# A change to a kernel

A Trainium2 kernel in raw Bass. Each change is traced through the code before it is run; then its result is given, and at the end why.

## The inputs

From the reference program:

~~~python
kernel_name = 'mk_cond_resid_d2_seqx_r4_5b225a'
~~~

The reference program's inputs, by name, type and shape:

~~~text
x: float32 [2, 1024, 256]
cond_1024: float32 [2, 256]
L0_cond_base_layer: float32 [256, 256]
L0_cond_w1: float32 [256, 256]
L0_cond_b1: float32 [256]
L0_cond_w2: float32 [256, 4096]
L0_cond_b2: float32 [4096]
L0_cond_ln_g: float32 [256]
L0_cond_ln_b: float32 [256]
L1_cond_Wx: float32 [256, 256]
L1_cond_Wh: float32 [256, 256]
L1_cond_b: float32 [256]
~~~

## The kernel

This version passes the check below. Parts that the changes do not touch are left out, as marked.

~~~python
from contextlib import ExitStack
import numpy as np
import concourse.bass as bass
from concourse import mybir
F32, F16 = mybir.dt.float32, mybir.dt.float16
ACT, ALU = mybir.ActivationFunctionType, mybir.AluOpType
P = 128
NB = 2
T = 1024
D = 256
NM = D // P
RANK = 8
COLS = NM * NB
BLOCK = 32
HALF = BLOCK // 2
NBLOCK = T // BLOCK
SCALE = 256.0
LN_EPS = 1e-5
A, B = 0, 1
def cond_recurrence(nc, x, cond, base, w1, b1, w2, b2, ln_g, ln_b, wx, wh, b, out):
    ctx = ExitStack()
    with ctx:
        def sb(name, shape, dt=F32):
            return ctx.enter_context(nc.sbuf_tensor(name, shape, dt))
        def pb(name, shape, dt=F32):
            return ctx.enter_context(nc.psum_tensor(name, shape, dt))
        def sem(name):
            return ctx.enter_context(nc.semaphore(name))
        ident = sb("ident", [P, P])
        ident16 = sb("ident16", [P, P], F16)
        wh_f = sb("wh_f", [P, NM, D])
        wx_f = sb("wx_f", [P, NM, D])
# ... lines 33 to 35 left out
        wh_s = sb("wh_s", [P, 2, NM, D], F16)
        wx_s = sb("wx_s", [P, 2, NM, D], F16)
        base_s = sb("base_s", [P, 2, NM, D], F16)
        lay_s = sb("lay_s", [P, 2, NB, NM, D], F16)
# ... lines 40 to 44 left out
        cond_r = sb("cond_r", [NB, D])
        cond_n = sb("cond_n", [NB, D])
        cond_c = sb("cond_c", [P, COLS])
        stats = sb("stats", [NB, 6])
        mv = sb("mv", [NB, 2])
        veps = sb("veps", [NB, 1])
        rstd = sb("rstd", [NB, 2])
        warm = sb("warm", [NB, 1])
        vec_r = sb("vec_r", [3 * NM, P])
        vec_c = sb("vec_c", [P, 3, NM])
        ae = sb("ae", [P, NM, NB])
# ... lines 56 to 63 stand in the diff
        xa_s = sb("xa_s", [NB * 4 * RANK, 2, NB, BLOCK], F16)
        x_in = sb("x_in", [P, P])
        x_f = sb("x_f", [P, BLOCK, NM, NB])
        x_s = sb("x_s", [P, 2, NM, NB, BLOCK], F16)
        y_new = sb("y_new", [P, BLOCK, NM, NB])
        y_cur = sb("y_cur", [P, BLOCK, NM, NB])
        y_s = sb("y_s", [P, 2, BLOCK, NM, NB], F16)
        h_f = sb("h_f", [P, BLOCK, COLS])
        h_pre = sb("h_pre", [P, 2, NM, NB], F16)
        h_rnd = sb("h_rnd", [P, 2, NM, NB], F16)
        h_lo = sb("h_lo", [P, 2, NM, NB], F16)
        o_sum = sb("o_sum", [P, HALF * COLS])
        o_row = sb("o_row", [HALF * COLS, P])
        acc = [pb(f"acc{par}", [P, 512]) for par in range(2)]
        pre = [pb(f"pre{half}", [P, NM, 512]) for half in range(2)]
        p_w = pb("p_w", [P, 512])
        p_f = pb("p_f", [P, 512])
        s_cond, s_vec, s_w1, s_b2, s_base = sem("s_cond"), sem("s_vec"), sem("s_w1"), sem("s_b2"), sem("s_base")
        s_w2 = [sem(f"s_w2_{n}") for n in range(4 * NM)]
        s_wh, s_wx, s_b, s_bw = sem("s_wh"), sem("s_wx"), sem("s_b"), sem("s_bw")
        s_ident = sem("s_ident")
        s_ones = sem("s_ones")
        s_hi = sem("s_hi")
        s_split = sem("s_split")
# ... lines 88 to 95 left out
        s_hmm = sem("s_hmm")
        s_hid = sem("s_hid")
        s_hidhi = sem("s_hidhi")
        s_w2hi = sem("s_w2hi")
        s_w2lo = sem("s_w2lo")
        s_abcol = sem("s_abcol")
# ... lines 102 to 108 stand in the diff
        s_xahi = sem("s_xahi")
        s_xas = sem("s_xas")
        s_layhi = sem("s_layhi")
        s_layer = sem("s_layer")
        s_link = sem("s_link")
        s_sum = [sem("s_sumA"), sem("s_sumB")]
        s_presum = [sem("s_presumA"), sem("s_presumB")]
        s_hpre = [sem("s_hpreA"), sem("s_hpreB")]
        s_hrnd = [sem("s_hrndA"), sem("s_hrndB")]
        s_hf = [sem("s_hfA"), sem("s_hfB")]
# ... lines 119 to 124 stand in the diff
        s_xturn = sem("s_xturn")
        s_xsplit = sem("s_xsplit")
        s_ymm = sem("s_ymm")
        s_ysplit = sem("s_ysplit")
        s_osum = sem("s_osum")
        s_oturn = sem("s_oturn")
        s_orow = sem("s_orow")
        s_store = sem("s_store")
        s_ofree = sem("s_ofree")
        s_own = sem("s_own")
        W2_PIECES = [(q, k) for q in range(4) for k in range(NM)]
        def tile_of_ab(q):
            return slice(q * P * RANK, (q + 1) * P * RANK)
        x_rows = x.rearrange("b t (m p) -> t m b p", p=P)
        out_rows = out.rearrange("b t (m p) -> t m b p", p=P)
        cols = lambda ap: ap.rearrange("p t m b -> p (t m b)")
        def take(eng, s, n):
            eng.wait_ge(s, n)
            eng.sem_clear(s)
        PARTS = [(0, 0), (1, 0), (0, 1), (1, 1)]
        LAYER = [(bb, mo, ki, pw, px) for bb in range(NB) for mo in range(NM) for ki in range(NM) for pw, px in PARTS]
        PRODUCTS = [(mo, None, 0, 0) for mo in range(NM)] + [(mo, ki, pw, py) for mo in range(NM) for ki in range(NM)
# ... lines 147 to 152 stand in the diff
            return slice(at, at + COLS)
        block = ctx.enter_context(nc.Block())
        @block.sync
        def _(sync):
            def load_w2(n):
                q, k = W2_PIECES[n]
# ... lines 159 to 171 stand in the diff
            sync.wait_ge(s_xfree, 1)
            sync.dma_start(x_in[:, :], x_rows[BLOCK:2 * BLOCK]).then_inc(s_xload, 16)
            sync.sem_inc(s_ofree, 1)
            def store(q, t0, more=True):
                sync.wait_ge(s_orow, q + 1)
                sync.dma_start(out_rows[t0], o_row[:, :]).then_inc(s_store, 16)
                sync.wait_ge(s_store, (q + 1) * 16)
                if more:
                    sync.sem_inc(s_ofree, 1)
            with sync.Fori(0, NBLOCK - 2) as i:
                sync.wait_ge(s_xfree, i + 2)
                sync.dma_start(x_in[:, :], x_rows[bass.ds((i + 2) * BLOCK, BLOCK)]).then_inc(s_xload, 16)
                for half in range(2):
                    store(i * 2 + half, bass.ds(i * BLOCK + half * HALF, HALF))
            for q in range(2 * (NBLOCK - 2), 2 * NBLOCK):
                store(q, slice(q * HALF, (q + 1) * HALF), more=q < 2 * NBLOCK - 1)
        @block.gpsimd
        def _(pool):
            nc.gpsimd.memset(ident[:, :], 0.0).then_inc(s_ident, 1)
# ... lines 191 to 203 stand in the diff
            pool.wait_ge(s_b, 16)
            step(1, nc.gpsimd.tensor_scalar(b_row[:, :], b_row[:, :], SCALE, None, ALU.mult))
            step(2, nc.gpsimd.tensor_copy(b_parts[:, 0, :], b_row[:, :]))
            step(3, nc.gpsimd.tensor_sub(b_rest[:, :], b_row[:, :], b_parts[:, 0, :]))
            step(4, nc.gpsimd.tensor_copy(b_parts[:, 1, :], b_rest[:, :]))
            step(5, nc.gpsimd.tensor_sub(b_parts[:, 2, :], b_rest[:, :], b_parts[:, 1, :]))
            pool.wait_ge(s_ones, 2)
# ... lines 211 to 221 stand in the diff
                for bb, mo, ki, pw, px in todo:
                    last = nc.tensor.matmul(py[:, mo, bb, :], lay_s[:, pw, bb, ki, mo * P:(mo + 1) * P],
                                            x_s[:, px, ki, bb, :], start=(bb, mo, ki, pw, px) == LAYER[0],
                                            stop=True, skip_group_check=True)
                return last
            def input_products(half, todo):
                t = slice(half * HALF, (half + 1) * HALF)
                for mo, ki, pw, py in todo:
                    dst = pre[half][:, mo, 0:HALF * NB]
                    out_channels = slice(mo * P, (mo + 1) * P)
                    if ki is None:
                        last = nc.tensor.matmul(dst, b_w[:, out_channels], ones[:, :], start=True, stop=True,
                                                skip_group_check=True)
                    else:
                        last = nc.tensor.matmul(dst, wx_s[:, pw, ki, out_channels], y_s[:, py, t, ki, :],
                                                start=False, stop=True, skip_group_check=True)
# ... lines 238 to 243 stand in the diff
            def chain_step(half, u, last=False):
                par = u % 2
                full = acc[par][:, z_cols(half, u)].rearrange("p (m b) -> p m b", b=NB)
                def onto(dst, pw, mo, ki, h):
                    return nc.tensor.matmul(dst, wh_s[:, pw, ki, mo * P:(mo + 1) * P], h[:, par, ki, :],
                                            start=False, stop=True, skip_group_check=True)
                for ki in range(NM):
                    pe.wait_ge(s_hpre[half], NM * u + ki + 1)
                    for mo in range(NM):
                        for pw in range(2):
                            onto(full[:, mo, :], pw, mo, ki, h_pre)
                if not last:
                    pe.wait_ge(s_hrnd[half], u + 1)
                    for mo in range(NM):
                        for ki in range(NM):
                            done = onto(pre[half][:, mo, u * NB:(u + 1) * NB], 0, mo, ki, h_rnd)
                        done.then_inc(s_presum[half], 1)
                pe.wait_ge(s_hlo[half], u + 1)
                for mo, ki in TILES:
# ... lines 263 to 272 stand in the diff
                    if 0 <= fill < 3 and not (last and half == B):
                        if fill == 0 and half == B:
# ... lines 275 to 280 stand in the diff
                    if u == 6 and not first:
                        clear_states(1 - half)
                    if u == 7 and not first:
                        pe.sem_clear(s_hlo[1 - half])
                    if half == A and not last:
                        if u == 5:
                            turn_x()
                        if u == LAYERS + 1:
                            take(pe, s_xsplit, 1)
                        if LAYERS < u <= LAYERS + 5:
                            product = layer_products(share(LAYER, 7, u - LAYERS - 1))
                        if u == LAYERS + 5:
                            product.then_inc(s_ymm, 1)
# ... lines 294 to 297 left out
            pe.wait_ge(s_vec, 48)
            nc.tensor.transpose(p_w[:, 64:64 + 3 * NM], vec_r[:, :], ident[0:3 * NM, 0:3 * NM]).then_inc(s_turn0, 1)
            pe.wait_ge(s_norm, 1)
            for k in range(NM):
                last = nc.tensor.transpose(acc[0][:, k * NB:(k + 1) * NB], cond_n[:, k * P:(k + 1) * P],
                                           ident[0:NB, 0:NB])
            last.then_inc(s_turn0, 1)
            pe.wait_ge(s_ae, 1)
            pe.wait_ge(s_w1, 16)
            for mo in range(NM):
                for k in range(NM):
# ... lines 309 to 315 stand in the diff
                for pw, ready in ((0, s_w2hi), (1, s_w2lo)):
                    pe.wait_ge(ready, n + 1)
                    for r in range(RANK):
                        c = 64 + (q * RANK + r) * 2 * NB
# ... lines 320 to 326 stand in the diff
                    q = 2 * side + k
                    done = nc.tensor.matmul(pre[A][0:NB * 4 * RANK, bank, k * P:(k + 1) * P],
                                            ab_st[:, q].rearrange("p b s r -> p (b s r)"), ident16[:, :],
# ... lines 330 to 337 stand in the diff
                    for pw, px in PARTS:
# ... lines 339 to 362 stand in the diff
                                               xa_s[:, px, :, :].rearrange("p b t -> p (b t)"),
                                               start=False, stop=True, skip_group_check=True)
            product.then_inc(s_ymm, 1)
            for par in range(2):
                nc.tensor.matmul(acc[par][:, 0:HALF * COLS], ident16[:, :], ident16[:, 0:HALF * COLS], start=True,
                                 stop=True, skip_group_check=True)
            pe.wait_ge(s_abts, 2)
# ... lines 370 to 386 stand in the diff
                half_steps(A)
# ... lines 388 to 394 stand in the diff
                nc.scalar.activation(h_pre[:, n % 2, m, :], src, func, scale=scale).then_inc(s_hpre[(n // HALF) % 2], 1)
            def give_h(n, src, func, scale, rounded=True, final=False):
                half = (n // HALF) % 2
                if not final:
                    nc.scalar.activation(p_f[:, 0:COLS], src, func, scale=scale).then_inc(s_hf[half], 1)
                if rounded:
# ... lines 401 to 420 stand in the diff
            def w2_high(n):
                q, k = W2_PIECES[n]
                act.wait_ge(s_w2[n], 16)
                nc.scalar.copy(w2_s[:, 0, k, tile_of_ab(q)], w2_f[:, k, tile_of_ab(q)]).then_inc(s_w2hi, 1)
            for n in range(3):
                w2_high(n)
            act.wait_ge(s_hmm, 1)
            act.wait_ge(s_vecc, 1)
            for m in range(NM):
                for dst in (hid_s[:, m, 0, :], hid[:, m, :]):
                    last = nc.scalar.activation(dst, p_w[:, 256 + m * NB:256 + (m + 1) * NB], ACT.Gelu, bias=vec_c[:, 2, m:m + 1])
            last.then_inc(s_hidhi, 1)
            def high(dst, src, s):
                act.wait_ge(s, 16)
                nc.scalar.activation(dst[:, 0].rearrange("p k n -> p (k n)"),
                                     src[:, :, :].rearrange("p k n -> p (k n)"), ACT.Copy,
# ... lines 437 to 458 stand in the diff
                half_block(A)
            half_block(B)
            half_block(A)
            half_block(B, last=True)
# ... lines 463 to 470 stand in the diff
            def split_x_low():
                dve.wait_ge(s_own, 1)
                nc.vector.tensor_sub(x_s[:, 1], px, x_s[:, 0]).then_inc(s_xsplit, 1)
            def finish_y():
                take(dve, s_ymm, 1)
                py = p_w[:, P:2 * P].rearrange("p (m b t) -> p t m b", m=NM, b=NB)
                nc.vector.scalar_tensor_tensor(y_new[:, :, :, :], x_f[:, :, :, :], 2.0, py,
                                               ALU.mult, ALU.add).then_inc(s_own, 1)
            def split_y_high():
                dve.wait_ge(s_own, 2)
                nc.vector.tensor_copy(cols(y_s[:, 0]), cols(y_new[:, :, :, :])).then_inc(s_own, 1)
            def split_y_low():
                take(dve, s_own, 3)
                nc.vector.tensor_sub(cols(y_s[:, 1]), cols(y_new[:, :, :, :]), cols(y_s[:, 0])).then_inc(s_ysplit, 1)
            def keep_y():
                nc.vector.tensor_copy(cols(y_cur[:, :, :, :]), cols(y_new[:, :, :, :])).then_inc(s_own, 1)
                take(dve, s_own, 1)
            def sum_out(half):
# ... lines 489 to 497 stand in the diff
                at = half * (HALF // 2) * COLS
                full = acc[par][:, at:at + (HALF // 2) * COLS].rearrange("p (t m b) -> p t m b", m=NM, b=NB)
                nc.vector.tensor_copy(full, early).then_inc(s_seed[par], 1)
            def chain_step(half, u):
                par = u % 2
                dve.wait_ge(s_hf[half], u + 1)
# ... lines 504 to 517 stand in the diff
                            sum_out(1 - half)
                        if u == 1:
                            dve.sem_clear(s_hf[1 - half])
                            dve.sem_clear(s_hkeep[1 - half])
                        if u == 2 and half == A:
                            keep_y()
                        if u == 3:
                            row_out()
                    if SEED - 1 <= u < SEED + 1 and not (last and half == B):
                        if u == SEED - 1:
                            take(dve, s_fill, 1)
                        dve.wait_ge(s_hkeep[half], u + 1)
                        seed(1 - half, (u - 1) % 2)
                    if half == B and not last and u == 0:
                        split_y_low()
                    if half == B or last:
                        continue
                    if u == 6:
                        keep_x()
                    if u == 7:
                        split_x_high()
                    if u == LAYERS:
                        split_x_low()
                    if u == LAYERS + 6:
# ... lines 542 to 552 stand in the diff
            linked(nc.vector.tensor_scalar(veps[:, :], mv[:, 1:2], LN_EPS, None, ALU.add))
            dve.sem_inc(s_var, 1)
            dve.wait_ge(s_sqrt, 1)
            linked(nc.vector.reciprocal(rstd[:, 0:1], rstd[:, 1:2]))
            linked(nc.vector.tensor_scalar(rstd[:, 1:2], rstd[:, 0:1], rstd[:, 0:1], veps[:, 0:1], ALU.mult, ALU.mult))
            linked(nc.vector.tensor_scalar(rstd[:, 1:2], rstd[:, 1:2], -0.5, 1.5, ALU.mult, ALU.add))
            linked(nc.vector.tensor_mul(rstd[:, 0:1], rstd[:, 0:1], rstd[:, 1:2]))
            nc.vector.tensor_scalar(cond_n[:, :], cond_r[:, :], mv[:, 0:1], rstd[:, 0:1],
                                    ALU.subtract, ALU.mult).then_inc(s_norm, 1)
            dve.wait_ge(s_turn0, 1)
            nc.vector.tensor_copy(cond_c[:, :], p_w[:, 0:COLS]).then_inc(s_condc, 1)
            nc.vector.tensor_copy(vec_c[:, :, :].rearrange("p v m -> p (v m)"),
                                  p_w[:, 64:64 + 3 * NM]).then_inc(s_vecc, 1)
            dve.wait_ge(s_vecc, 1)
            dve.wait_ge(s_turn0, 2)
            for k in range(NM):
                last = nc.vector.tensor_scalar(ae[:, k, :], acc[0][:, k * NB:(k + 1) * NB], vec_c[:, 0, k:k + 1],
                                               vec_c[:, 1, k:k + 1], ALU.mult, ALU.add)
            last.then_inc(s_ae, 1)
            def w2_low(n):
                q, k = W2_PIECES[n]
                dve.wait_ge(s_w2hi, n + 1)
                nc.vector.tensor_sub(w2_s[:, 1, k, tile_of_ab(q)], w2_f[:, k, tile_of_ab(q)],
# ... lines 576 to 606 stand in the diff
                st = ab_st[:, q].rearrange("p q b s r -> p (q b) s r")
# ... lines 608 to 633 stand in the diff
                half_steps(A)
            half_steps(B)
            half_steps(A, last=True)
# ... lines 637 to 643 stand in the diff
    from concourse.bass_utils import run_bass_kernel_spmd
    ins = dict(x=x, cond=cond_1024, base=L0_cond_base_layer, w1=L0_cond_w1, b1=L0_cond_b1, w2=L0_cond_w2,
               b2=L0_cond_b2, ln_g=L0_cond_ln_g, ln_b=L0_cond_ln_b, wx=L1_cond_Wx, wh=L1_cond_Wh, b=L1_cond_b)
    nc = bacc.Bacc("TRN2", target_bir_lowering=False, num_devices=1)
    arrays, args = {}, {}
# ... lines 649 to 652 left out
    args["out"] = nc.dram_tensor("out_dram", (NB, T, D), F32, kind="ExternalOutput").ap()
# ... lines 654 to 656 left out
~~~

## The check

Each version is built for the chip and then run in the instruction-level simulator with its race detector on. The run must end, and the outputs must be finite and agree with the reference within bounds. A version can fail by a data race, a semaphore race, a deadlock, NaN or inf, wrong values, a read of memory that it has not written, or a refusal by the build. The simulator fills memory that was never written with NaN and refuses most reads of bytes that still belong to an earlier tile.

## Change 1, to the kernel above

~~~diff
--- before.py
+++ after.py
@@ -56,8 +56,7 @@
         hid = sb("hid", [P, NM, NB])
         hid_s = sb("hid_s", [P, NM, 2, NB], F16)
         w2_s = sb("w2_s", [P, 2, NM, 2 * D * RANK], F16)
-        ab_sum = sb("ab_sum", [P, 4, RANK, NB])
-        b2_c = sb("b2_c", [P, 4, RANK])
+        b2_q = sb("b2_q", [4, P * RANK])
         ab_f = sb("ab_f", [P, 4, NB, RANK])
         ab_st = sb("ab_st", [P, 4, NB, 4, RANK], F16)
         ab_t = sb("ab_t", [NB * 4 * RANK, 4, P], F16)
@@ -102,7 +101,6 @@
         s_abst = sem("s_abst")
         s_abt = sem("s_abt")
         s_abts = sem("s_abts")
-        s_lmm = sem("s_lmm")
         s_basehi = sem("s_basehi")
         s_baselo = sem("s_baselo")
         s_xa = sem("s_xa")
@@ -119,6 +117,9 @@
         s_hlo = [sem("s_hloA"), sem("s_hloB")]
         s_hkeep = [sem("s_hkeepA"), sem("s_hkeepB")]
         s_fill = sem("s_fill")
+        s_b2turn, s_b2seed = sem("s_b2turn"), sem("s_b2seed")
+        s_xhi0, s_yhi0, s_ylo0, s_yrest = sem("s_xhi0"), sem("s_yhi0"), sem("s_ylo0"), sem("s_yrest")
+        s_laysum = sem("s_laysum")
         s_seed = [sem("s_seed0"), sem("s_seed1")]
         s_xload = sem("s_xload")
         s_xfree = sem("s_xfree")
@@ -147,6 +148,7 @@
                                                              for pw, py in PARTS]
         INPUT = sorted(PRODUCTS, key=lambda product: product[0])
         TILES = [(mo, ki) for mo in range(NM) for ki in range(NM)]
+        BASE = [(bb, c, pw) for bb in range(NB) for c in range(2 * NM) for pw in range(2)]
         FILL, FIRST_FILL, LAYERS, SEED = 2, 6, 8, 10
         def z_cols(half, u):
             at = (half * (HALF // 2) + u // 2) * COLS
@@ -159,13 +161,11 @@
                 sync.dma_start(w2_f[:, k, tile_of_ab(q)], w2[k * P:(k + 1) * P, tile_of_ab(q)]).then_inc(s_w2[n], 16)
             sync.dma_start(cond_r[:, :], cond).then_inc(s_cond, 16)
             load_w2(0)
-            for n, v in enumerate((ln_g, ln_b, b1)):
-                sync.dma_start(vec_r[n * NM:(n + 1) * NM, :], v.rearrange("(m p) -> m p", p=P)).then_inc(s_vec, 16)
             sync.dma_start(w1_f[:, :, :], w1.rearrange("(k p) n -> p k n", p=P)).then_inc(s_w1, 16)
-            load_w2(1)
-            sync.dma_start(x_in[:, :], x_rows[0:BLOCK]).then_inc(s_xload, 16)
-            for n in range(2, len(W2_PIECES)):
+            for n in range(1, len(W2_PIECES)):
                 load_w2(n)
+                if n == 3:
+                    sync.dma_start(x_in[:, :], x_rows[0:BLOCK]).then_inc(s_xload, 16)
             sync.dma_start(base_f[:, :, :], base.rearrange("(k p) n -> p k n", p=P)).then_inc(s_base, 16)
             sync.dma_start(wh_f[:, :, :], wh.rearrange("(k p) n -> p k n", p=P)).then_inc(s_wh, 16)
             sync.dma_start(wx_f[:, :, :], wx.rearrange("(k p) n -> p k n", p=P)).then_inc(s_wx, 16)
@@ -191,13 +191,13 @@
             nc.gpsimd.memset(ident16[:, :], 0.0).then_inc(s_ident, 1)
             nc.gpsimd.memset(ones[:, :], 1.0).then_inc(s_ones, 1)
             nc.gpsimd.memset(b_w[:, :], 0.0).then_inc(s_ones, 1)
-            nc.gpsimd.memset(xa_s[:, :, :, :], 0.0).then_inc(s_ones, 1)
+            nc.gpsimd.memset(ab_st[:, :, :, :, :], 0.0).then_inc(s_ones, 1)
             pool.wait_ge(s_ident, 2)
             for e in (ident, ident16):
                 nc.gpsimd.affine_select(out=e[:, :], in_=e[:, :], compare_op=ALU.not_equal, fill=1.0,
                                         base=0, pattern=[[-1, P]], channel_multiplier=1).then_inc(s_ident, 1)
             pool.dma_start(b_row[:, :], b.rearrange("(a n) -> a n", a=1)).then_inc(s_b, 16)
-            pool.dma_start(b2_c[:, :, :], b2.rearrange("(q p r) -> p q r", q=4, r=RANK)).then_inc(s_b2, 16)
+            pool.dma_start(b2_q[:, :], b2.rearrange("(q n) -> q n", q=4)).then_inc(s_b2, 16)
             def step(n, ins):
                 ins.then_inc(s_bparts, 1)
                 pool.wait_ge(s_bparts, n)
@@ -211,11 +211,15 @@
             pool.dma_start(b_w[0:3, :], b_parts[0:1, :, :]).then_inc(s_bw, 16)
         @block.tensor
         def _(pe):
+            turned = [0]
             def turn_x():
-                take(pe, s_xload, 16)
+                turned[0] += 1
+                pe.wait_ge(s_xload, 16 * turned[0])
                 nc.tensor.transpose(p_w[:, 0:P], x_in[:, :], ident[:, :]).then_inc(s_xturn, 1)
-            def turn_out():
-                take(pe, s_osum, 1)
+            def turn_out(last=False):
+                pe.wait_ge(s_osum, 1)
+                if not last:
+                    pe.sem_clear(s_osum)
                 nc.tensor.transpose(p_w[0:HALF * COLS, 0:P], o_sum[:, :], ident[:, :]).then_inc(s_oturn, 1)
             def layer_products(todo):
                 py = p_w[:, P:2 * P].rearrange("p (m b t) -> p m b t", m=NM, b=NB)
@@ -238,6 +242,18 @@
                 return last
             def share(todo, n, k):
                 return todo[k * n:(k + 1) * n]
+            def base_products(todo):
+                for bb, c, pw in todo:
+                    cols_c = slice(c * P, (c + 1) * P)
+                    last = nc.tensor.matmul(pre[B][:, bb, cols_c], ident16[:, :],
+                                            base_s[:, pw].rearrange("p k n -> p (k n)")[:, cols_c],
+                                            start=(bb, c, pw) == BASE[0], stop=True, skip_group_check=True)
+                return last
+            def state_products(todo, h):
+                for pw, mo, ki in todo:
+                    last = nc.tensor.matmul(pre[A][:, mo, 0:NB], wh_s[:, pw, ki, mo * P:(mo + 1) * P], h[:, 0, ki, :],
+                                            start=False, stop=True, skip_group_check=True)
+                return last
             def clear_states(half):
                 pe.sem_clear(s_hpre[half])
                 pe.sem_clear(s_hrnd[half])
@@ -263,10 +279,17 @@
                     done = onto(full[:, mo, :], 0, mo, ki, h_lo)
                 done.then_inc(s_sum[half], 1)
             def half_steps(half, first=False, last=False):
-                for u in range(HALF):
-                    if u >= SEED and u < SEED + 2 and not (last and half == B):
-                        take(pe, s_seed[u % 2], 1)
+                for u in range(1 if first else 0, HALF):
+                    seeded = (SEED <= u < SEED + 2 and not (last and half == B)) or (first and u < 3)
+                    if seeded:
+                        pe.wait_ge(s_seed[u % 2], 1)
                     chain_step(half, u, last=last and half == B and u == HALF - 1)
+                    if seeded:
+                        pe.sem_clear(s_seed[u % 2])
+                    if first and u < 3:
+                        summed = base_products(BASE[7 + 3 * u:10 + 3 * u])
+                        if u == 2:
+                            summed.then_inc(s_laysum, 1)
                     if u == 1 and not first:
                         turn_out()
                     fill = u - (FIRST_FILL if first else FILL)
@@ -275,6 +298,7 @@
                             take(pe, s_ysplit, 1)
                         if first and fill == 0:
                             pe.wait_ge(s_layer, 2 * NB)
+                            pe.wait_ge(s_yrest, 1)
                         filled = input_products(1 - half, share(INPUT, 6, fill))
                         if fill == 2:
                             filled.then_inc(s_fill, 1)
@@ -309,7 +333,15 @@
                     last = nc.tensor.matmul(p_w[:, 256 + mo * NB:256 + (mo + 1) * NB], w1_f[:, k, mo * P:(mo + 1) * P],
                                             ae[:, k, :], start=k == 0, stop=k == NM - 1)
             last.then_inc(s_hmm, 1)
+            pe.wait_ge(s_b2, 16)
+            for r in range(RANK):
+                nc.tensor.transpose(acc[1][:, 64 + 4 * r:64 + 4 * (r + 1)],
+                                    b2_q[:, :].rearrange("q (p r) -> q r p", r=RANK)[:, r, :], ident[0:4, 0:4])
+            pe.wait_ge(s_ones, 3)
+            nc.tensor.matmul(acc[0][:, 64:64 + P], ident16[:, :], ab_st[:, 0:2].rearrange("p q b s r -> p (q b s r)"),
+                             start=True, stop=True, skip_group_check=True).then_inc(s_b2turn, 1)
             pe.wait_ge(s_hid, 1)
+            pe.wait_ge(s_b2seed, 1)
             for n, (q, k) in enumerate(W2_PIECES):
                 if n == 2:
                     turn_x()
@@ -320,7 +352,7 @@
                         w = w2_s[:, pw, k, tile_of_ab(q)].rearrange("p (d r) -> p r d", r=RANK)
                         last = nc.tensor.matmul(acc[0][:, c:c + 2 * NB], w[:, r, :],
                                                 hid_s[:, k].rearrange("p s b -> p (s b)"),
-                                                start=n == 0 and pw == 0 and r == 0, stop=True, skip_group_check=True)
+                                                start=False, stop=True, skip_group_check=True)
             last.then_inc(s_abcol, 1)
             def turn_ab(side, bank):
                 for k in range(NM):
@@ -330,8 +362,7 @@
                                             start=k == 0, stop=True, skip_group_check=True)
                 done.then_inc(s_abt, 1)
             py = p_w[:, P:2 * P].rearrange("p (m c) -> p m c", m=NM)
-            take(pe, s_xsplit, 1)
-            pe.wait_ge(s_basehi, 1)
+            pe.wait_ge(s_xsplit, 1)
             pe.wait_ge(s_baselo, 1)
             for mo in range(NM):
                 for ki in range(NM):
@@ -339,24 +370,22 @@
                         nc.tensor.matmul(py[:, mo, :], base_s[:, pw, ki, mo * P:(mo + 1) * P],
                                          x_s[:, px, ki, :, :].rearrange("p b t -> p (b t)"),
                                          start=mo + ki + pw + px == 0, stop=True, skip_group_check=True)
-            for bb in range(NB):
-                for pw in range(2):
-                    nc.tensor.matmul(pre[B][:, bb, :], ident16[:, :], base_s[:, pw].rearrange("p k n -> p (k n)"),
-                                     start=pw == 0, stop=True, skip_group_check=True)
             pe.wait_ge(s_abst, 1)
             turn_ab(1, 0)
             pe.wait_ge(s_abst, 2)
-            for ki in range(NM):
-                for px in range(2):
-                    xa = nc.tensor.matmul(acc[1][0:NB * 4 * RANK, 0:NB * BLOCK],
-                                          ab_st[:, ki].rearrange("p b s r -> p (b s r)"),
-                                          x_s[:, px, ki, :, :].rearrange("p b t -> p (b t)"),
-                                          start=ki + px == 0, stop=True, skip_group_check=True)
+            for bb in range(NB):
+                rows = slice(bb * 4 * RANK, (bb + 1) * 4 * RANK)
+                for ki in range(NM):
+                    for px in range(2):
+                        xa = nc.tensor.matmul(acc[1][rows, bb * BLOCK:(bb + 1) * BLOCK],
+                                              ab_st[:, ki, bb].rearrange("p s r -> p (s r)"), x_s[:, px, ki, bb, :],
+                                              start=ki + px == 0, stop=True, skip_group_check=True)
             xa.then_inc(s_xa, 1)
             turn_ab(0, 1)
+            base_products(BASE[0:4])
+            pe.sem_clear(s_xsplit)
             pe.wait_ge(s_abts, 1)
-            pe.wait_ge(s_xas, NB)
-            pe.wait_ge(s_ones, 3)
+            pe.wait_ge(s_xas, 1)
             for mo in range(NM):
                 for px in range(2):
                     product = nc.tensor.matmul(py[:, mo, :], ab_t[:, 2 + mo, :],
@@ -370,17 +399,27 @@
             for bb in range(NB):
                 rows = slice(bb * 4 * RANK, (bb + 1) * 4 * RANK)
                 for k in range(NM):
-                    layer = nc.tensor.matmul(pre[B][:, bb, k * D:(k + 1) * D], ab_t[rows, k, :],
-                                             ab_t[rows, 2:4, :].rearrange("p k d -> p (k d)"), start=False, stop=True,
-                                             skip_group_check=True)
-                layer.then_inc(s_lmm, 1)
-            take(pe, s_ysplit, 1)
-            pe.wait_ge(s_split, 1)
+                    nc.tensor.matmul(pre[B][:, bb, k * D:(k + 1) * D], ab_t[rows, k, :],
+                                     ab_t[rows, 2:4, :].rearrange("p k d -> p (k d)"), start=bb == 1 and k == 0,
+                                     stop=True, skip_group_check=True)
             pe.wait_ge(s_bw, 16)
-            input_products(A, INPUT).then_inc(s_fill, 1)
-            for par in range(2):
-                take(pe, s_seed[par], 1)
-            pe.wait_ge(s_split, 2)
+            input_products(A, [product for product in INPUT if product[1] is None])
+            pe.wait_ge(s_hi, 2)
+            pe.wait_ge(s_hpre[A], NM)
+            state_products([(0, mo, ki) for mo, ki in TILES], h_pre)
+            pe.wait_ge(s_hlo[A], 1)
+            state_products([(0, mo, ki) for mo, ki in TILES], h_lo)
+            pe.wait_ge(s_split, 3)
+            state_products([(1, mo, 0) for mo in range(NM)], h_pre)
+            pe.wait_ge(s_yhi0, 1)
+            input_products(A, [product for product in INPUT if product[1] is not None and product[3] == 0])
+            pe.wait_ge(s_ylo0, 1)
+            input_products(A, [product for product in INPUT if product[1] is not None and product[3] == 1])
+            pe.wait_ge(s_split, 4)
+            for mo in range(NM):
+                state_products([(1, mo, 1)], h_pre).then_inc(s_presum[A], 1)
+            base_products(BASE[4:8]).then_inc(s_laysum, 1)
+            base_products(BASE[8:10])
             half_steps(A, first=True)
             for _ in range(NBLOCK - 2):
                 half_steps(B)
@@ -388,7 +427,7 @@
             half_steps(B)
             half_steps(A, last=True)
             half_steps(B, last=True)
-            turn_out()
+            turn_out(last=True)
         @block.scalar
         def _(act):
             def give_pre(n, m, src, func, scale):
@@ -401,20 +440,41 @@
                     nc.scalar.activation(h_rnd[:, n % 2].rearrange("p m b -> p (m b)"), src, func,
                                          scale=scale).then_inc(s_hrnd[half], 1)
                 nc.scalar.activation(h_f[:, (n - 1) % BLOCK, :], src, func, scale=scale).then_inc(s_hkeep[half], 1)
+            def layer_high(bb, k):
+                act.wait_ge(s_laysum, bb + 1)
+                nc.scalar.copy(lay_s[:, 0, bb, k, :], pre[B][:, bb, k * D:(k + 1) * D]).then_inc(s_layhi, 1)
+            def first_step():
+                act.wait_ge(s_seed[0], 1)
+                for m in range(NM):
+                    give_pre(1, m, pre[A][:, m, 0:NB], ACT.Tanh, 1.0 / SCALE)
+                src = pre[A][:, :, 0:NB]
+                nc.scalar.activation(p_f[:, 0:COLS].rearrange("p (m b) -> p m b", b=NB), src, ACT.Tanh,
+                                     scale=1.0 / SCALE).then_inc(s_hf[A], 1)
+                nc.scalar.activation(h_f[:, 0, :].rearrange("p (m b) -> p m b", b=NB), src, ACT.Tanh,
+                                     scale=1.0 / SCALE).then_inc(s_hkeep[A], 1)
+                nc.scalar.activation(h_rnd[:, 1], src, ACT.Tanh, scale=1.0 / SCALE).then_inc(s_hrnd[A], 1)
             def half_block(half, first=False, last=False):
-                for u in range(HALF):
+                for u in range(1 if first else 0, HALF):
                     final = last and u == HALF - 1
                     n = half * HALF + u + 1
                     if not final:
                         for m in range(NM):
                             act.wait_ge(s_presum[half], NM * u + m + 1)
                             give_pre(n, m, pre[half][:, m, u * NB:(u + 1) * NB], ACT.Tanh, 1.0 / SCALE)
-                    act.wait_ge(s_sum[half], u + 1)
+                    act.wait_ge(s_sum[half], u if first else u + 1)
                     give_h(n, acc[u % 2][:, z_cols(half, u)], ACT.Tanh, 1.0 / SCALE,
                            rounded=not (last and u >= HALF - 2), final=final)
                     if u == 1 and not first:
                         act.sem_clear(s_presum[1 - half])
                         act.sem_clear(s_sum[1 - half])
+                    if first and u <= 2 * NB:
+                        layer_high((u - 1) // NM, (u - 1) % NM)
+                    if first and u == 6:
+                        act.wait_ge(s_yrest, 1)
+                        nc.scalar.copy(y_cur[:, :, :, :].rearrange("p t m b -> p (t m b)"),
+                                       y_new[:, :, :, :].rearrange("p t m b -> p (t m b)"))
+            for n, v in enumerate((ln_g, ln_b, b1)):
+                act.dma_start(vec_r[n * NM:(n + 1) * NM, :], v.rearrange("(m p) -> m p", p=P)).then_inc(s_vec, 16)
             act.wait_ge(s_var, 1)
             nc.scalar.activation(rstd[:, 1:2], veps[:, :], ACT.Sqrt).then_inc(s_sqrt, 1)
             nc.scalar.activation(warm[:, :], veps[:, :], ACT.Gelu)
@@ -437,22 +497,24 @@
                                      scale=SCALE).then_inc(s_hi, 1)
             for n in range(3, len(W2_PIECES)):
                 w2_high(n)
+                if n == 5:
+                    act.wait_ge(s_xturn, 1)
+                    nc.scalar.copy(cols(x_f[:, :, :, :]), p_w[:, 0:P]).then_inc(s_xfree, 1)
+                    nc.scalar.copy(x_s[:, 0], p_w[:, 0:P].rearrange("p (t m b) -> p m b t", m=NM, b=NB)).then_inc(s_xhi0, 1)
             act.wait_ge(s_base, 16)
             nc.scalar.copy(base_s[:, 0].rearrange("p k n -> p (k n)"),
                            base_f[:, :, :].rearrange("p k n -> p (k n)")).then_inc(s_basehi, 1)
-            high(wx_s, wx_f, s_wx)
-            high(wh_s, wh_f, s_wh)
             act.wait_ge(s_condc, 1)
             for m in range(NM):
                 give_pre(0, m, cond_c[:, m * NB:(m + 1) * NB], ACT.Copy, 1.0)
             give_h(0, cond_c[:, :], ACT.Copy, 1.0)
+            high(wx_s, wx_f, s_wx)
+            high(wh_s, wh_f, s_wh)
             for n, side in enumerate((1, 0)):
                 act.wait_ge(s_abt, n + 1)
                 nc.scalar.copy(ab_t[:, 2 * side:2 * side + 2, :].rearrange("p q d -> p (q d)"),
                                pre[A][0:NB * 4 * RANK, n, 0:NM * P]).then_inc(s_abts, 1)
-            for bb in range(NB):
-                act.wait_ge(s_lmm, bb + 1)
-                nc.scalar.copy(lay_s[:, 0, bb].rearrange("p k n -> p (k n)"), pre[B][:, bb, :]).then_inc(s_layhi, 1)
+            first_step()
             half_block(A, first=True)
             for _ in range(NBLOCK - 2):
                 half_block(B)
@@ -463,8 +525,10 @@
         @block.vector
         def _(dve):
             px = p_w[:, 0:P].rearrange("p (t m b) -> p m b t", m=NM, b=NB)
+            turned = [1]
             def keep_x():
-                take(dve, s_xturn, 1)
+                turned[0] += 1
+                dve.wait_ge(s_xturn, turned[0])
                 nc.vector.tensor_copy(cols(x_f[:, :, :, :]), p_w[:, 0:P]).then_inc(s_xfree, 1)
             def split_x_high():
                 nc.vector.tensor_copy(x_s[:, 0], px).then_inc(s_own, 1)
@@ -489,9 +553,12 @@
                 steps = slice(half * HALF, (half + 1) * HALF)
                 nc.vector.tensor_add(o_sum[:, :], cols(y_cur[:, steps]),
                                      h_f[:, steps, :].rearrange("p t c -> p (t c)")).then_inc(s_osum, 1)
-            def row_out():
-                take(dve, s_oturn, 1)
-                take(dve, s_ofree, 1)
+            def row_out(last=False):
+                dve.wait_ge(s_oturn, 1)
+                dve.wait_ge(s_ofree, 1)
+                if not last:
+                    dve.sem_clear(s_oturn)
+                    dve.sem_clear(s_ofree)
                 nc.vector.tensor_copy(o_row[:, :], p_w[0:HALF * COLS, 0:P]).then_inc(s_orow, 1)
             def seed(half, par):
                 early = pre[half][:, :, 0:HALF * NB].rearrange("p m (t q b) -> p t q m b", q=2, b=NB)[:, :, par]
@@ -504,14 +571,18 @@
                 nc.vector.tensor_sub(h_lo[:, par].rearrange("p m b -> p (m b)"), p_f[:, 0:COLS],
                                      h_pre[:, par].rearrange("p m b -> p (m b)")).then_inc(s_hlo[half], 1)
             def layer_low(bb, k):
-                dve.wait_ge(s_layhi, bb + 1)
+                dve.wait_ge(s_layhi, NM * (bb + 1))
                 nc.vector.tensor_sub(lay_s[:, 1, bb, k, :], pre[B][:, bb, k * D:(k + 1) * D],
                                      lay_s[:, 0, bb, k, :]).then_inc(s_layer, 1)
             def half_steps(half, first=False, last=False):
-                for u in range(HALF):
+                for u in range(1 if first else 0, HALF):
                     chain_step(half, u)
-                    if first and u < 2 * NB:
-                        layer_low(u // NM, u % NM)
+                    if first and u == 1:
+                        y_high0(B)
+                        dve.wait_ge(s_yhi0, 2)
+                        y_low0(B, s_yrest)
+                    if first and 2 <= u < 2 + 2 * NB:
+                        layer_low((u - 2) // NM, (u - 2) % NM)
                     if not first:
                         if u == 0:
                             dve.wait_ge(s_hkeep[half], 1)
@@ -542,11 +613,22 @@
                         finish_y()
                     if u == LAYERS + 7:
                         split_y_high()
+            def y_new0(half):
+                t = slice(half * HALF, (half + 1) * HALF)
+                py = p_w[:, P:2 * P].rearrange("p (m b t) -> p t m b", m=NM, b=NB)
+                return nc.vector.scalar_tensor_tensor(y_new[:, t], x_f[:, t], 2.0, py[:, t], ALU.mult, ALU.add)
+            def y_high0(half):
+                t = slice(half * HALF, (half + 1) * HALF)
+                nc.vector.tensor_copy(cols(y_s[:, 0, t]), cols(y_new[:, t])).then_inc(s_yhi0, 1)
+            def y_low0(half, done):
+                t = slice(half * HALF, (half + 1) * HALF)
+                nc.vector.tensor_sub(cols(y_s[:, 1, t]), cols(y_new[:, t]), cols(y_s[:, 0, t])).then_inc(done, 1)
             count = [0]
             def linked(ins):
                 count[0] += 1
                 ins.then_inc(s_link, 1)
                 dve.wait_ge(s_link, count[0])
+            nc.vector.memset(acc[1][0:NB * 4 * RANK, 0:NB * BLOCK], 0.0)
             dve.wait_ge(s_cond, 16)
             linked(nc.vector.bn_stats(stats[:, :], cond_r[:, :]))
             linked(nc.vector.bn_aggr(mv[:, :], stats[:, :]))
@@ -576,31 +658,32 @@
                                      w2_s[:, 0, k, tile_of_ab(q)]).then_inc(s_w2lo, 1)
             for n in range(2):
                 w2_low(n)
+            dve.wait_ge(s_b2turn, 1)
+            pab = acc[0][:, 64:64 + 4 * RANK * 2 * NB].rearrange("p (c s b) -> p s b c", s=2, b=NB)
+            b2_c = acc[1][:, 64:64 + 4 * RANK].rearrange("p (r q) -> p q r", q=4)
+            for bb in range(NB):
+                seeded = nc.vector.tensor_copy(pab[:, 1, bb].rearrange("p (q r) -> p q r", r=RANK), b2_c)
+            seeded.then_inc(s_b2seed, 1)
             dve.wait_ge(s_hidhi, 1)
             nc.vector.tensor_sub(hid_s[:, :, 1, :], hid[:, :, :], hid_s[:, :, 0, :]).then_inc(s_hid, 1)
-            def low(dst, src, n):
-                dve.wait_ge(s_hi, n + 1)
-                nc.vector.scalar_tensor_tensor(
-                    dst[:, 1].rearrange("p k n -> p (k n)"), src[:, :, :].rearrange("p k n -> p (k n)"), SCALE,
-                    dst[:, 0].rearrange("p k n -> p (k n)"), ALU.mult, ALU.subtract).then_inc(s_split, 1)
+            def low(dst, src, k, n):
+                dve.wait_ge(s_hi, n)
+                nc.vector.scalar_tensor_tensor(dst[:, 1, k, :], src[:, k, :], SCALE, dst[:, 0, k, :],
+                                               ALU.mult, ALU.subtract).then_inc(s_split, 1)
             for n in range(2, len(W2_PIECES)):
                 w2_low(n)
-                if n == 4:
-                    keep_x()
-                    split_x_high()
-                    split_x_low()
+                if n == 5:
+                    dve.wait_ge(s_xhi0, 1)
+                    nc.vector.tensor_sub(x_s[:, 1], px, x_s[:, 0]).then_inc(s_xsplit, 1)
             dve.wait_ge(s_basehi, 1)
             nc.vector.tensor_sub(base_s[:, 1].rearrange("p k n -> p (k n)"), base_f[:, :, :].rearrange("p k n -> p (k n)"),
                                  base_s[:, 0].rearrange("p k n -> p (k n)")).then_inc(s_baselo, 1)
-            dve.wait_ge(s_b2, 16)
+            chain_step(A, 0)
+            low(wx_s, wx_f, 0, 1)
             dve.wait_ge(s_abcol, 1)
-            pab = acc[0][:, 64:64 + 4 * RANK * 2 * NB].rearrange("p (c s b) -> p s c b", s=2, b=NB)
-            linked(nc.vector.tensor_add(ab_sum[:, :, :, :].rearrange("p q r b -> p (q r) b"), pab[:, 1],
-                                        b2_c[:, :, :].rearrange("p q r -> p (q r)").unsqueeze(2)
-                                        .broadcast_to([P, 4 * RANK, NB])))
             for bb in range(NB):
-                last = nc.vector.tensor_add(ab_f[:, :, bb, :], ab_sum[:, :, :, bb],
-                                            pab[:, 0, :, bb].rearrange("p (q r) -> p q r", r=RANK))
+                last = nc.vector.tensor_reduce(ab_f[:, :, bb, :], pab[:, :, bb].rearrange("p s (q r) -> p q r s", r=RANK),
+                                               mybir.AxisListType.X, ALU.add)
             linked(last)
             for side, hi, lo in ((1, slice(0, 4, 2), slice(1, 4, 2)), (0, slice(0, 2), slice(2, 4))):
                 q = slice(2 * side, 2 * side + 2)
@@ -608,26 +691,24 @@
                 full = ab_f[:, q].rearrange("p q b r -> p (q b) r").unsqueeze(2).broadcast_to([P, 2 * NB, 2, RANK])
                 linked(nc.vector.tensor_copy(st[:, :, hi, :], full))
                 nc.vector.tensor_sub(st[:, :, lo, :], full, st[:, :, hi, :]).then_inc(s_abst, 1)
-            def rows_of(bb):
-                return slice(bb * 4 * RANK, (bb + 1) * 4 * RANK)
-            dve.wait_ge(s_ones, 3)
+            low(wx_s, wx_f, 1, 1)
             dve.wait_ge(s_xa, 1)
-            for bb in range(NB):
-                nc.vector.tensor_copy(xa_s[rows_of(bb), 0, bb, :],
-                                      acc[1][rows_of(bb), bb * BLOCK:(bb + 1) * BLOCK]).then_inc(s_xahi, 1)
-            for bb in range(NB):
-                dve.wait_ge(s_xahi, bb + 1)
-                nc.vector.tensor_sub(xa_s[rows_of(bb), 1, bb, :], acc[1][rows_of(bb), bb * BLOCK:(bb + 1) * BLOCK],
-                                     xa_s[rows_of(bb), 0, bb, :]).then_inc(s_xas, 1)
-            low(wx_s, wx_f, 0)
-            finish_y()
-            split_y_high()
-            split_y_low()
-            low(wh_s, wh_f, 1)
-            take(dve, s_fill, 1)
-            for par in range(2):
+            xa = acc[1][0:NB * 4 * RANK, 0:NB * BLOCK].rearrange("p (b t) -> p b t", b=NB)
+            linked(nc.vector.tensor_copy(xa_s[:, 0], xa))
+            nc.vector.tensor_sub(xa_s[:, 1], xa, xa_s[:, 0]).then_inc(s_xas, 1)
+            low(wh_s, wh_f, 0, 2)
+            dve.wait_ge(s_ymm, 1)
+            linked(y_new0(A))
+            y_high0(A)
+            dve.wait_ge(s_yhi0, 1)
+            y_low0(A, s_ylo0)
+            low(wh_s, wh_f, 1, 2)
+            y_new0(B).then_inc(s_link, 1)
+            dve.sem_clear(s_ymm)
+            dve.wait_ge(s_presum[A], NM)
+            for par in (1, 0):
                 seed(A, par)
-            keep_y()
+            dve.wait_ge(s_link, count[0] + 1)
             half_steps(A, first=True)
             for _ in range(NBLOCK - 2):
                 half_steps(B)
@@ -637,7 +718,7 @@
             half_steps(B, last=True)
             dve.wait_ge(s_hkeep[A], 1)
             sum_out(B)
-            row_out()
+            row_out(last=True)
 def kernel(x, cond_1024, L0_cond_base_layer, L0_cond_w1, L0_cond_b1, L0_cond_w2, L0_cond_b2, L0_cond_ln_g,
            L0_cond_ln_b, L1_cond_Wx, L1_cond_Wh, L1_cond_b):
     import concourse.bacc as bacc
~~~

### Trace

1. Hunks in order.
 - Buffers: `ab_sum`, `b2_c` go; `b2_q` [4, 1024] arrives. `s_lmm` goes; `s_b2turn`, `s_b2seed`, `s_xhi0`, `s_yhi0`, `s_ylo0`, `s_yrest`, `s_laysum` arrive.
 - `BASE`: 16 products for `pre[B]`.
 - Sync: `vec_r` loads move to the ScalarE queue; the x load follows `load_w2(3)`.
 - Pool: the third memset on `s_ones` is `ab_st` instead of `xa_s`; b2 loads as rows.
 - PE: counted `s_xload`, late clears, `base_products`, `state_products`, b2 transposes into `acc[1]`, a zero matmul in `acc[0]`, per-batch xa, step 0 in `pre[A]`, loop from u = 1.
 - ACT: `layer_high`, `first_step`, x copies, y_cur copy.
 - DVE: `acc[1]` memset, b2 seed, `tensor_reduce`, half-wise y, per-k `low`, seeds in order (1, 0).

2. Does `b2_q` hold the old layout? Old: index q·1024 + p·8 + r. New row q, view `q (p r) -> q r p`, slice r gives [4,128]; the transpose yields [128,4] at columns 64+4r, and `"p (r q) -> p q r"` reads it back. Same element. PE waits `s_b2` 16. Space grows by about 4 KB per partition beside large w2 buffers that are far below the limit.

3. Is the `acc[0]` seed kept? The zero matmul writes columns 64:192 (2·2·4·8 = 128 zero columns) with start=True, so the bits are set there. DVE waits `s_b2turn`, writes the s=1 plane, then `s_b2seed`; PE waits it and every w2 matmul has start=False. By the Trainium skill's PSUM page a VectorE write leaves the bits alone, so the products add to b2. `tensor_reduce` over s then sums hi, lo and b2 once. Its view is [P,4,8,2] into [P,4,8]; shapes fit.

4. Who orders `ab_st`? The Pool memset is third on `s_ones`; PE waits 3 and reads; DVE writes only after `s_b2turn`. `xa_s` lost its memset: `linked(nc.vector.tensor_copy(xa_s[:, 0], xa))` and the subtraction cover all 64 rows and both batches.

5. Off-diagonal xa: DVE memsets `acc[1][0:64, 0:64]` before the statistics, and PE reaches `acc[1]` after `s_norm` and `s_ae`. The b2 transposes touch 64:96 only. The xa matmuls write rows 0:32 columns 0:32 and rows 32:64 columns 32:64; each start clears bits in its own quadrant, never data. Zeros survive.

6. Initial x path. PE `turn_x` at n=2 waits 16; ACT after `w2_high(5)` waits `s_xturn` 1, copies x_f then x_s high, giving `s_xhi0`; DVE at n=5 waits it before reading p_w, so no two readers collide. PE writes py after `s_xsplit`. A cycle? PE at n=2 needs the load, `s_hid` and w2 lows 1 and 2, all given before DVE's n=5. None. Counts: `turned` 2 on PE waits 32, DVE waits `s_xturn` 2; the reload waits `s_xfree`, so counts advance one at a time to 512.

7. `pre[B]`. BASE[0:4] is bank 0, c=0,1; BASE[0] clears bank 0. Layer bb=0: k=0 adds on columns 0:256, k=1 finds clear bits and overwrites 256:512. bb=1, k=0 starts bank 1; k=1 overwrites. BASE[4:8] adds c=2,3 and raises `s_laysum` to 1. BASE[8:10], then u=1 [10:13], u=2 [13:16], raising it to 2. All 16 appear once.

8. Readers: ACT `layer_high` at u=1,2 reads bank 0 while PE writes bank 1; at u=3,4 it waits 2. DVE `layer_low` at u=2,3 waits `s_layhi` 2, at u=4,5 waits 4, so ACT has left the bank. Does DVE's wait at u=2 stall ACT u=2? ACT needs `s_sum` 2, which needs h_lo from `chain_step(half, 2)`, issued before `layer_low`. No cycle. `s_layer` 4 arrives at u=5; PE waits at u=6 before refilling `pre[B]`.

9. Step 0. `pre[A]` held the ab transposes until `s_abts` 2, which PE waits. Bias with start=True, then wh·h: hi·pre, hi·lo, lo ki=0, lo ki=1, and wx with y high and y low. `s_split` goes wx0, wx1, wh0, wh1 = 1..4; PE's 3 covers both wx lows and wh0. `s_hpre[A]` 2 and `s_hlo[A]` 1 come from `give_pre(0)` and DVE's `chain_step(A, 0)`. DVE reaches that early and needs only ACT's `give_h(0)`.

10. Hand-over: `s_presum[A]` = 2, DVE seeds par 1 then par 0 reading `pre[A]`; ACT waits `s_seed[0]`, so it does not read beside DVE. `first_step` gives hpre 3,4, hf 2, hkeep 2, hrnd last 2. PE at u=1 waits `s_seed[1]`, hpre 3 and 4, writes `acc[1]`; it writes `pre[A]` only after hrnd 2, when ACT has finished reading. Presum becomes 3,4, which ACT awaits as NM·1+m+1. `s_sum` runs one short, matched by `u if first else u + 1`.

11. Could PE clear `s_seed[0]` before ACT's wait? The clear follows `chain_step(A, 2)`, which waits hpre 5, raised by ACT after `first_step`. Closed. The next increments at u=9 and 10 come later in the chain.

12. y halves: `y_new0(B)` is awaited through `s_link` count+1. DVE reads p_w; PE writes p_w next at u=5, after h_lo of later steps. `s_yhi0` 2 comes after PE passed its wait for 1, since DVE first waits presum. ACT copies y_new to y_cur at u=6 behind `s_yrest`; `finish_y` at u=14 and `sum_out` in B follow ACT's later increments. PE's u=6 fill also waits `s_yrest`.

13. `s_own` starts at 0 for the first A half: 1 at u=7, 2 at u=14, 3 at u=15, taken at B u=0. `s_fill` now rises first at u=8 and is taken at u=9. `s_ymm` and `s_xsplit` are cleared long before their next increments.

14. Weighing: no fault found. The riskiest access is `first_step` reading `pre[A]` between DVE seeds and PE's update; `act.wait_ge(s_seed[0], 1)` and `pe.wait_ge(s_hrnd[half], u + 1)` close it. Residual doubt lies in left-out PE lines and builder rules. The forecast is a pass.

Verdict before the run: it passes the check (chance of passing: 82 in 100).

### Result

The version passed the check.

## Why change 1 passed

A near version failed with a data race:

~~~text
PsumBankConflict: PSUM bank conflict (core 0): PE WRITE(pre1) and the earlier Activation READ(pre1) both use PSUM bank 4, partitions 0-31, and nothing orders them: the earlier instruction is Activation instruction #30 and engine PE is only synchronized with Activation instructions through #29.
Prior Instruction I-23891 : ACT TensorCopy wait:S[s_lmm]>=1 out=[dt.float16@lay_s_set:[[2048, 128], [1, 256]]] in=[dt.float32@pre1_set:[[1024, 128], [1, 256]]]  update:S[s_layhi]++1
[cut]
~~~

From that version to this one (the hunks that bear on the fault; 2 others are left out):

~~~diff
--- before.py
+++ after.py
@@ -102,5 +102,4 @@
         s_abt = sem("s_abt")
         s_abts = sem("s_abts")
-        s_lmm = sem("s_lmm")
         s_basehi = sem("s_basehi")
         s_baselo = sem("s_baselo")
@@ -288,7 +287,7 @@
                     if seeded:
                         pe.sem_clear(s_seed[u % 2])
-                    if first and u < 5:
-                        summed = base_products(share(BASE, 2, u + 3))
-                        if u % 2 == 0:
+                    if first and u < 3:
+                        summed = base_products(BASE[7 + 3 * u:10 + 3 * u])
+                        if u == 2:
                             summed.then_inc(s_laysum, 1)
                     if u == 1 and not first:
@@ -401,8 +400,7 @@
                 rows = slice(bb * 4 * RANK, (bb + 1) * 4 * RANK)
                 for k in range(NM):
-                    layer = nc.tensor.matmul(pre[B][:, bb, k * D:(k + 1) * D], ab_t[rows, k, :],
-                                             ab_t[rows, 2:4, :].rearrange("p k d -> p (k d)"), start=bb == 1 and k == 0,
-                                             stop=True, skip_group_check=True)
-                layer.then_inc(s_lmm, 1)
+                    nc.tensor.matmul(pre[B][:, bb, k * D:(k + 1) * D], ab_t[rows, k, :],
+                                     ab_t[rows, 2:4, :].rearrange("p k d -> p (k d)"), start=bb == 1 and k == 0,
+                                     stop=True, skip_group_check=True)
             pe.wait_ge(s_bw, 16)
             input_products(A, [product for product in INPUT if product[1] is None])
@@ -421,5 +419,6 @@
             for mo in range(NM):
                 state_products([(1, mo, 1)], h_pre).then_inc(s_presum[A], 1)
-            base_products(share(BASE, 4, 1)).then_inc(s_laysum, 1)
+            base_products(BASE[4:8]).then_inc(s_laysum, 1)
+            base_products(BASE[8:10])
             half_steps(A, first=True)
             for _ in range(NBLOCK - 2):
@@ -442,17 +441,17 @@
                                          scale=scale).then_inc(s_hrnd[half], 1)
                 nc.scalar.activation(h_f[:, (n - 1) % BLOCK, :], src, func, scale=scale).then_inc(s_hkeep[half], 1)
-            def layer_high(bb, k, ready, n):
-                act.wait_ge(ready, n)
+            def layer_high(bb, k):
+                act.wait_ge(s_laysum, bb + 1)
                 nc.scalar.copy(lay_s[:, 0, bb, k, :], pre[B][:, bb, k * D:(k + 1) * D]).then_inc(s_layhi, 1)
             def first_step():
+                act.wait_ge(s_seed[0], 1)
                 for m in range(NM):
-                    act.wait_ge(s_presum[A], m + 1)
                     give_pre(1, m, pre[A][:, m, 0:NB], ACT.Tanh, 1.0 / SCALE)
                 src = pre[A][:, :, 0:NB]
                 nc.scalar.activation(p_f[:, 0:COLS].rearrange("p (m b) -> p m b", b=NB), src, ACT.Tanh,
                                      scale=1.0 / SCALE).then_inc(s_hf[A], 1)
-                nc.scalar.activation(h_rnd[:, 1], src, ACT.Tanh, scale=1.0 / SCALE).then_inc(s_hrnd[A], 1)
                 nc.scalar.activation(h_f[:, 0, :].rearrange("p (m b) -> p m b", b=NB), src, ACT.Tanh,
                                      scale=1.0 / SCALE).then_inc(s_hkeep[A], 1)
+                nc.scalar.activation(h_rnd[:, 1], src, ACT.Tanh, scale=1.0 / SCALE).then_inc(s_hrnd[A], 1)
             def half_block(half, first=False, last=False):
                 for u in range(1 if first else 0, HALF):
@@ -469,7 +468,6 @@
                         act.sem_clear(s_presum[1 - half])
                         act.sem_clear(s_sum[1 - half])
-                    if first and u in (1, 3, 5):
-                        bb, k = divmod((u + 1) // 2, NM)
-                        layer_high(bb, k, s_laysum, (u + 1) // 2)
+                    if first and u <= 2 * NB:
+                        layer_high((u - 1) // NM, (u - 1) % NM)
                     if first and u == 6:
                         act.wait_ge(s_yrest, 1)
@@ -517,5 +515,4 @@
                 nc.scalar.copy(ab_t[:, 2 * side:2 * side + 2, :].rearrange("p q d -> p (q d)"),
                                pre[A][0:NB * 4 * RANK, n, 0:NM * P]).then_inc(s_abts, 1)
-            layer_high(0, 0, s_lmm, 1)
             first_step()
             half_block(A, first=True)
@@ -573,5 +572,5 @@
                                      h_pre[:, par].rearrange("p m b -> p (m b)")).then_inc(s_hlo[half], 1)
             def layer_low(bb, k):
-                dve.wait_ge(s_layhi, bb * NM + k + 1)
+                dve.wait_ge(s_layhi, NM * (bb + 1))
                 nc.vector.tensor_sub(lay_s[:, 1, bb, k, :], pre[B][:, bb, k * D:(k + 1) * D],
                                      lay_s[:, 0, bb, k, :]).then_inc(s_layer, 1)
~~~

The place most likely to break was the sharing of `pre[B]` between PE's late base products and ScalarE's first read.

The near version ran `layer_high(0, 0, s_lmm, 1)`, the message's instruction #30. `s_lmm` rose after batch 0's layer matmuls, but PE still had `base_products(share(BASE, 4, 1))` to issue: BASE[4:8], batch 0, columns 256:512 of the same bank. ScalarE read columns 0:256, and PE was synchronized only through #29. That product is the likely PE partner, since the message does not give its id.

The rule is in the Trainium skill's PSUM page: two engines in one bank and quadrant at once conflict even at disjoint columns. The message agrees in going by bank 4 and partitions 0-31; its conflict sentence says nothing of columns.

In this version ScalarE's first read waits `s_laysum` >= 1, raised by BASE[4:8], the last of these writes into batch 0's bank. BASE[8:16] goes to batch 1's bank, and `s_laysum` reaches 2 only after BASE[13:16]. PE next writes batch 0's bank at u = 6, after `pe.wait_ge(s_layer, 2 * NB)`. `dve.wait_ge(s_layhi, NM * (bb + 1))` keeps DVE out until ScalarE has read both halves of a bank. The near version's per-k wait would let those two overlap; not run.

On a chip. No chip run of this version is shown, and a pass in the simulator leaves that open.

The trace in hindsight. Steps 7 and 8 decided it: they place all 16 BASE products by bank and match `s_laysum` 1 and 2 to ScalarE's reads, which is where the near version failed. Step 14 names the `pre[A]` hand-over as the riskiest access; that is sound, though the near run's conflict was in `pre[B]`. Step 2's space judgement rests partly on left-out declarations such as `w2_f`. The pass settles the doubts in step 14 about left-out PE lines and builder rules, for the build and simulator only.

To carry over. When accumulation into a PSUM bank is split so that some products come later, check that a reader on another engine waits for the last write into that bank, not the last write to the columns it reads, or that each later write into the bank waits for that reader, and that two reading engines are ordered per bank and quadrant.
